# A change to a kernel

A Trainium2 kernel in raw Bass. Each change is traced through the code before it is run; then its result is given, and at the end why.

## The inputs

The reference program's inputs, by name, type and shape:

~~~text
L0_attn_x: float32 [2, 1024, 128]
L0_attn_norm_w: float32 [128]
L0_attn_Wq: float32 [128, 128]
L0_attn_Wk: float32 [128, 128]
L0_attn_Wv: float32 [128, 128]
L0_attn_Wqf: float32 [8, 16]
L0_attn_Wkf: float32 [8, 16]
L0_attn_Wout: float32 [256, 128]
L0_ffn_Wgate: float32 [128, 8]
L0_ffn_bgate: float32 [8]
L0_ffn_W1: float32 [8, 128, 256]
L0_ffn_b1: float32 [8, 256]
L0_ffn_W2: float32 [8, 128, 256]
L0_ffn_b2: float32 [8, 256]
L0_ffn_Wg: float32 [8, 256, 256]
L0_ffn_bg: float32 [8, 256]
L0_ffn_Wl: float32 [8, 256, 256]
L0_ffn_bl: float32 [8, 256]
L0_ffn_W3: float32 [8, 256, 128]
L0_ffn_b3: float32 [8, 128]
~~~

## The kernel

This version passes the check below. Parts that the changes do not touch are left out, as marked.

~~~python
from contextlib import ExitStack
import numpy as np
import concourse.bass as bass
from concourse import mybir
ALU = mybir.AluOpType
ACT = mybir.ActivationFunctionType
AX = mybir.AxisListType
F32 = mybir.dt.float32
BF16 = mybir.dt.bfloat16
B, T, D = 2, 1024, 128
H, HD = 16, 8
WINDOW = 64
CH = 128
NC = B * T // CH
GC = 4
NG = NC // GC
GT = GC * CH
UNITS = 4
UD = HD + 1
NF = UD * (UD + 1) // 2
FS = 48
PR = 2 * FS
NP = H // 2
SLOTS = [(0, 2), (1, 1), (2, 0), (0, 1), (1, 0), (0, 0)]
RUNS = [(0, 0, 0, 3), (3, 0, 1, 2), (5, 0, 2, 1)]
KP = HD * len(SLOTS)
ROW_VALID, ROW_ONE = KP + WINDOW, KP + WINDOW + 1
KR = KP + WINDOW + 2
BIG = -1.0e30
E, F = 8, 256
TOPK = 2
N = B * T
REGION = N + CH
ROW = D + 2 * E
NT = TOPK * N // CH + E
RESULTS = TOPK * N
EPS_LN, EPS_RMS, EPS_LIN = 1e-5, 1e-6, 1e-6
def constants():
# ... lines 39 to 70 left out
    c["iota8"] = np.tile(np.arange(E, dtype=np.float32), (128, 1))
    c["region0"] = np.tile(np.arange(E, dtype=np.float32) * REGION, (128, 1))
# ... lines 73 to 85 left out
def build(nc, ins, con, out, dbg=None):
    with ExitStack() as ctx:
        sb = lambda n, s, d=F32: ctx.enter_context(nc.sbuf_tensor(n, s, d))
        sem = lambda n: ctx.enter_context(nc.semaphore(n))
        dram = lambda n, s, d=F32: nc.dram_tensor(n, s, d).ap()
# ... lines 91 to 95 left out
        identb = sb("identb", [128, 128], BF16)
        sums = sb("sums", [KR, 2, PR], BF16)
        blockdiag = sb("blockdiag", [D, D])
        statemask = sb("statemask", [PR, 4 * UD])
        keep = sb("keep", [128, NC + 1])
        norm_w = sb("norm_w", [D, 1])
# ... lines 102 to 104 left out
        wout = sb("wout", [D, 2, D])
        wfeat = sb("wfeat", [16, 2, D])
        mblk = sb("mblk", [D, D])
        wa = sb("wa", [D, D])
        minus_half = sb("minus_half", [128, NC])
        x_all = sb("x_all", [CH, NC, D])
        stats = sb("stats", [CH, NC, 6])
        mv = sb("mv", [CH, NC, 2])
        vareps = sb("vareps", [CH, 2, NC])
        rstd = sb("rstd", [CH, NC])
        rboth = sb("rboth", [CH, NC])
        xscale = sb("xscale", [CH, NC])
        xbias = sb("xbias", [CH, NC])
        h_tok = sb("h_tok", [CH, GC, D])
        hT = sb("hT", [D, WINDOW + N])
        kv_tok = sb("kv_tok", [CH, NC + 1, 3, D])
        rest = sb("rest", [D, 3, GT])
        w12_ = sb("w12", [D, E * 2 * F])
        wgl_ = sb("wgl", [128, E * 2 * 2 * F])
        qa = wgl_[:, 0:3 * N].bitcast(BF16).rearrange("p (a s t) -> p a s t", a=2, s=3)
        kp = w12_[:, 0:3 * (WINDOW + N) // 2].bitcast(BF16).rearrange("p (s t) -> p s t", s=3)
        qas_ = sb("qas", [128, 2, 2, H, CH], BF16)
        ks_ = sb("ks", [128, 2, 2, H, CH], BF16)
        qas, qs, as_, ks = qas_[0:KR], qas_[0:KR, :, 0], qas_[0:KR, :, 1], ks_[0:KR]
        u_tok = sb("u_tok", [CH, H, UD])
        usum = sb("usum", [CH, H])
        ut = sb("ut", [CH, H, UD])
        phik = sb("phik", [CH, 2, H, FS])
        v1 = sb("v1", [CH, 2, 2, H, 32])
        state = sb("state", [PR, H, 32])
        sadd = sb("sadd", [PR, 4, UD])
        mrow = sb("mrow", [128, 4])
        mneg = sb("mneg", [128, 2, 2, 4], BF16)
        phiq = sb("phiq", [PR, 2, 2, CH])
        amat = sb("amat", [CH, 2, 4, CH])
        pmat = sb("pmat", [CH, 2, 8, WINDOW])
# ... lines 141 to 155 left out
        before = sb("before", [128, 128], BF16)
# ... lines 157 to 188 left out
        b3 = sb("b3", [128, E, D])
        late0 = kv_tok[:].rearrange("p c w d -> p (c w d)")
        bgl = late0[:, 0:E * 2 * F].rearrange("p (e f) -> p e f", e=E)
        w3 = late0[:, E * 2 * F:E * 2 * F + E * 2 * D].rearrange("p (e k d) -> p e k d", e=E, k=2)
# ... lines 193 to 207 left out
        ps = ctx.enter_context(nc.psum_tensor("ps", [128, 8, 512], F32))
        SQ, ST, A, OUT0, OUT1, PHI, KV, TR = range(8)
        w_in, c_in, s_in = sem("w_in"), sem("c_in"), sem("s_in")
        x_in = [sem(f"x_in{g}") for g in range(NG)]
        zeroed = sem("zeroed")
        wstep, wstep_c = sem("wstep"), sem("wstep_c")
        mv_ready, ve_ready, pow_ready, rb_ready, h_ready = (sem(n) for n in ("mv_ready", "ve_ready", "pow_ready", "rb_ready", "h_ready"))
        hps_ready, hT_ready = sem("hps_ready"), sem("hT_ready")
        proj_ready, part0, rest1, part1, part2 = (sem(n) for n in ("proj_ready", "part0", "rest1", "part1", "part2"))
        kv_proj, kv_copied = sem("kv_proj"), sem("kv_copied")
        parts_out = [sem(f"parts_out{g}") for g in range(NG)]
        stack_in = [sem("stack_in0"), sem("stack_in1")]
        sq_ready, max_done, nh_done, mneg_ready = sem("sq_ready"), sem("max_done"), sem("nh_done"), sem("mneg_ready")
        a_ready, square_done, amask_ready = sem("a_ready"), sem("square_done"), sem("amask_ready")
        phi_ready, phisq_done, inter_done = sem("phi_ready"), sem("phisq_done"), sem("inter_done")
        us, ut_done, phik_ready, kv_ready, sadd_done, state_done = (sem(n) for n in ("us", "ut_done", "phik_ready", "kv_ready", "sadd_done", "state_done"))
        st_ready, exp_done, out_ready, evac_done = sem("st_ready"), sem("exp_done"), sem("out_ready"), sem("evac_done")
        t_lin, t_win, t_cat, cat_copied, wout_ready = (sem(n) for n in ("t_lin", "t_win", "t_cat", "cat_copied", "wout_ready"))
        z1, z2, norm_lin, norm_win = sem("z1"), sem("z2"), sem("norm_lin"), sem("norm_win")
        xaffine, xh_ready, x1_ready, st2_done, mv2_ready, ve2_ready, rstd2_ready, h2_ready = (
            sem(n) for n in ("xaffine", "xh_ready", "x1_ready", "st2_done", "mv2_ready", "ve2_ready", "rstd2_ready", "h2_ready"))
        done = sem("done")
        settled = sem("settled")
        xin_ready = [sem(f"xin_ready{k}") for k in range(4)]
        y_out = [sem(f"y_out{k}") for k in range(4)]
        (r_logit, r_top, r_idx, r_idxf, r_oh, r_member, r_gap, r_egap, r_ws, r_w, r_w2, r_tmp, r_row, r_place, r_placed, r_slotf, r_slot,
         r_count, pos_ready, staged, scattered) = tuple(sem(n) for n in (
             "r_logit", "r_top", "r_idx", "r_idxf", "r_oh", "r_member", "r_gap", "r_egap", "r_ws", "r_w", "r_w2", "r_tmp", "r_row", "r_place",
             "r_placed", "r_slotf", "r_slot", "r_count", "pos_ready", "staged")) + ([sem("scattered0"), sem("scattered1")],)
        tab, tail_ready, table_ready, padded = sem("tab"), sem("tail_ready"), sem("table_ready"), sem("padded")
        e_in, b_in = sem("e_in"), sem("b_in")
        (tzx_ready, zx_copied, x12_ready, x12_added, z_ready, meta_copied, meta_ready, gl_ready, gl_added, silu_done, o_ready, to_ready,
         oT_copied, y_ready, y_added, y_weighted) = (sem(n) for n in (
             "tzx_ready", "zx_copied", "x12_ready", "x12_added", "z_ready", "meta_copied", "meta_ready", "gl_ready", "gl_added",
             "silu_done", "o_ready", "to_ready", "oT_copied", "y_ready", "y_added", "y_weighted"))
        res_in = [sem(f"res_in{g}") for g in range(NG)]
        res_sum, out_sum = sem("res_sum"), sem("out_sum")
        TZX, X12, Y, TO, GL = SQ, ST, A, PHI, OUT0
        def settle(engine):
            engine.wait_ge(settled, 1)
        def computed(engine, value):
            if not isinstance(value, int):
                value = engine.snap(engine.to_reg(value))
            settle(engine)
            return value
        def run_steps(engine, step, places=()):
            def turns(i, k):
                return lambda d: i + (k + d) // 4
            def run(j, k, i, known, at):
                for d in places:
                    if at + d not in known and (not isinstance(j, int) or 0 <= j + d < NT):
                        known[at + d] = engine.value_load(table[0:1, 0, bass.ds(j + d, 1)], min_val=0, max_val=E - 1)
                step(j, k, turns(i, k), lambda d: known[at + d])
# ... lines 261 to 271 left out
        N_W, N_C = 9, 16
        WRITES = 9
        STACKS = 16 * 3 * len(RUNS)
        split = lambda n: ins[n].rearrange("(a e) f -> a e f", a=1).to_broadcast([128, E, ins[n].shape[1]])
        def part_of(g, t, part):
            if t == 1:
                return kp[:, part, bass.ds(g * GT + WINDOW, GT)]
            return qa[:, t // 2, part, bass.ds(g * GT, GT)]
        def pad_regions(engine, experts):
            engine.wait_ge(tail_ready, 1)
            for e in experts:
                row = engine.value_load(tail_i[0:1, e:e + 1], min_val=0, max_val=E * REGION - CH)
                engine.dma_start(routed[bass.ds(row, CH), :], padrows[:]).then_inc(padded, 16)
        block = ctx.enter_context(nc.Block())
        @block.sync
        def _(sp):
# ... lines 288 to 303 left out
            def write_parts(g):
                sp.wait_ge(part2, 3 * (g + 1))
                for p in range(3):
                    for t in range(2):
                        sp.dma_start(qa_parts[p, :, t, :, g * GT:(g + 1) * GT].rearrange("d h t -> h d t"),
                                     qa[:, t, p, g * GT:(g + 1) * GT]).then_inc(parts_out[g], 16)
                    lo = WINDOW + g * GT if g else 0
                    sp.dma_start(k_parts[2 - p, :, :, lo:WINDOW + (g + 1) * GT].rearrange("d h t -> h d t"),
                                 kp[:, p, lo:WINDOW + (g + 1) * GT]).then_inc(parts_out[g], 16)
            def load_stack(c, p, i):
                if not isinstance(c, int) or c >= 2:
                    sp.wait_ge(out_ready, UNITS * (2 * i + p - 1))
                for s, qp, kpp, n in RUNS:
                    rows = slice(HD * s, HD * (s + n))
                    sp.dma_start(qas[rows, p].rearrange("r a h t -> r (a h) t"),
                                 qa_parts[qp:qp + n, :, :, :, bass.ds(c * CH, CH)].rearrange("s d a h t -> (s d) (a h) t")).then_inc(stack_in[p], 16)
                    for w in range(2):
                        sp.dma_start(ks[rows, p, w],
                                     k_parts[kpp:kpp + n, :, :, bass.ds(c * CH + w * WINDOW, CH)].rearrange("s d h t -> (s d) h t")).then_inc(stack_in[p], 16)
                if p == 0:
                    sp.dma_start(ks[ROW_VALID:ROW_VALID + 1, p, 0], con["valid"][bass.ds(c, 1)]).then_inc(stack_in[p], 16)
            write_parts(0)
            sp.wait_ge(parts_out[0], 16 * WRITES)
            sp.wait_ge(s_in, 16 * 8)
            load_stack(0, 0, 0)
            load_stack(1, 1, 0)
            for g in range(1, NG):
                write_parts(g)
            sp.dma_start(b12[:, :, 0:F], split("b1")).then_inc(b_in, 16)
            sp.dma_start(b12[:, :, F:], split("b2")).then_inc(b_in, 16)
            sp.dma_start(b3[:], split("b3")).then_inc(b_in, 16)
            for g in range(1, NG):
                sp.wait_ge(parts_out[g], 16 * WRITES)
            for c in range(2, 4):
                load_stack(c, c % 2, c // 2)
            with sp.Fori(2, NC // 2) as i:
                for p in range(2):
                    load_stack(i * 2 + p, p, i)
            sp.wait_ge(phik_ready, NC + 1)
            sp.dma_start(bgl[:, :, 0:F], split("bg")).then_inc(b_in, 16)
            sp.dma_start(bgl[:, :, F:], split("bl")).then_inc(b_in, 16)
            for k in range(2):
                sp.dma_start(w3[:, :, k, :], ins["W3"][:, k * 128:(k + 1) * 128, :].rearrange("e d f -> d e f")).then_inc(b_in, 16)
            sp.dma_start(routed[E * REGION:E * REGION + CH, :], padrows[:]).then_inc(padded, 16)
            pad_regions(sp, range(0, E // 2))
            sp.wait_ge(table_ready, 1)
            sp.wait_ge(padded, 16 * (E + 1))
            for p in range(2):
                sp.wait_ge(scattered[p], 16 * NC)
            def load_tile(j, k):
                if not isinstance(j, int) or j >= 4:
                    sp.wait_ge(tzx_ready, computed(sp, j - 1))
                    sp.wait_ge(meta_copied, computed(sp, j - 3))
                row = sp.value_load(table[0:1, 1, bass.ds(j, 1)], min_val=0, max_val=E * REGION)
                sp.dma_start(xin[:, k, :], routed[bass.ds(row, CH), :]).then_inc(xin_ready[k], 16)
# ... lines 359 to 374 left out
        def _(pe):
            mm = nc.tensor.matmul
            pe.wait_ge(w_in, 16 * N_W)
            mm(ps[:, TR, 0:D], wfeat[:, 0, :], wfeat[:, 1, :], start=True, stop=True).then_inc(wstep, 1)
            pe.wait_ge(wstep_c, 1)
            mm(ps[:, A, 0:D], wqT[:], mblk[:], start=True, stop=True).then_inc(wstep, 1)
            def transposes(g):
                pe.wait_ge(h_ready, g + 1)
                if not isinstance(g, int) or g:
                    pe.wait_ge(hT_ready, g)
                for cc in range(GC):
                    t = nc.tensor.transpose(ps[:, TR, cc * CH:(cc + 1) * CH], h_tok[:, cc, :], ident[:])
                t.then_inc(hps_ready, 1)
            def group(g, last):
                pe.wait_ge(hT_ready, g + 1)
                pe.wait_ge(wstep_c, 2)
                for t, w in enumerate((wq[:], wkv[:, 0, :], wa[:])):
                    if not isinstance(g, int) or g:
                        pe.wait_ge(rest1, 3 * (g - 1) + t + 1)
                    mm(ps[:, SQ + t, :], w, hT[:, bass.ds(g * GT + WINDOW, GT)], start=True, stop=True).then_inc(proj_ready, 1)
                if not last:
                    transposes(g + 1)
                for cc in range(GC):
                    bank, lo = OUT0 + cc % 2, g * GT + cc * CH
                    if not isinstance(g, int) or g or cc > 1:
                        pe.wait_ge(kv_copied, GC * g + cc - 1)
                    mm(ps[:, bank, 0:2 * D], hT[:, lo + WINDOW:lo + WINDOW + CH], wkv[:].rearrange("p a d -> p (a d)"),
                       start=True, stop=True)
                    mm(ps[:, bank, 2 * D:3 * D], hT[:, lo:lo + CH], wkv[:, 1, :],
                       start=True, stop=True).then_inc(kv_proj, 1)
# ... lines 405 to 410 left out
            def post(c, u, p):
                static = isinstance(c, int)
                has = [not static or 0 <= c - k < NC for k in range(4)]
                if u == 0 and has[1]:
                    pe.wait_ge(evac_done, UNITS * c)
                    if not static or c > 1:
                        pe.wait_ge(x1_ready, c - 1)
                    if not static or c > 2:
                        pe.wait_ge(r_logit, c - 2)
                    for s in range(4):
                        t = nc.tensor.transpose(ps[:, TR, s * CH:(s + 1) * CH], linT[:, 1 - p, s, :], ident[:])
                    t.then_inc(t_lin, 1)
                if u == 1 and has[1]:
                    pe.wait_ge(norm_lin, c)
                    for s in range(4):
                        t = nc.tensor.transpose(ps[:, TR, s * CH:(s + 1) * CH], winT[:, 1 - p, s, :], ident[:])
                    t.then_inc(t_win, 1)
                if u == 2:
                    if has[1]:
                        pe.wait_ge(norm_win, c)
                    else:
                        pe.wait_ge(x1_ready, NC)
                        pe.wait_ge(r_logit, c - 2)
                    if has[3]:
                        pe.wait_ge(r_member, c - 2)
                        mm(ps[:, TR, 384:384 + E], before[:], member[:], start=True, stop=True)
                        mm(ps[:, TR, 392:392 + E], ones[:], member[:], start=True, stop=True).then_inc(pos_ready, 1)
                    if has[1]:
                        for s in range(2):
                            t = nc.tensor.transpose(ps[:, TR, s * CH:(s + 1) * CH], att[:, s].rearrange("p h d -> p (h d)"), ident[:])
                    if has[2]:
                        pe.wait_ge(h2_ready, c - 1)
                        t = nc.tensor.transpose(ps[:, TR, 2 * CH:3 * CH], h2[:, p, :], ident[:])
                    if has[1] or has[2]:
                        t.then_inc(t_cat, 1)
                if u == 3 and (has[1] or has[2]):
                    pe.wait_ge(cat_copied, c)
                    if has[3]:
                        pe.wait_ge(r_count, c - 2)
                    if has[1]:
                        mm(ps[:, TR, 384:384 + D], catT[:, 0, :], wout[:, 0, :], start=True, stop=False)
                        t = mm(ps[:, TR, 384:384 + D], catT[:, 1, :], wout[:, 1, :], start=False, stop=True)
                    if has[2]:
                        t = mm(ps[:, TR, 0:E], catT[:, 2, :], wgate[:], start=True, stop=True)
                    t.then_inc(wout_ready, 1)
            def window_scores(n, u, p, i):
                if u == 0:
                    pe.wait_ge(stack_in[p], (STACKS + 16 * (1 - p)) * (i + 1))
                if not isinstance(n, int) or n:
                    pe.wait_ge(max_done, n)
                j, hf = u // 2, u % 2
                for hh in range(8):
                    h = 8 * hf + hh
                    r = WINDOW * (hh % 2)
                    t = mm(ps[r:r + WINDOW, SQ, (hh // 2) * CH:(hh // 2 + 1) * CH], qs[:, p, h, j * WINDOW:(j + 1) * WINDOW],
                           ks[:, p, j, h, :], start=True, stop=True)
                t.then_inc(sq_ready, 1)
            def linear_scores(n, u, p):
                if not isinstance(n, int) or n:
                    pe.wait_ge(square_done, n)
                for g in range(4):
                    t = mm(ps[:, A, g * CH:(g + 1) * CH], ks[:, p, 1, 4 * u + g, :], as_[:, p, 4 * u + g, :], start=True, stop=True)
                t.then_inc(a_ready, 1)
                if not isinstance(n, int) or n:
                    pe.wait_ge(phisq_done, n)
                for k in range(2):
                    for par in range(2):
                        t = mm(ps[0:PR, PHI, k * CH:(k + 1) * CH], sums[:, par, :], as_[:, p, 4 * u + 2 * k + par, :],
                               start=par == 0, stop=par == 1)
                t.then_inc(phi_ready, 1)
            def chunk(c, p, i):
                first = isinstance(c, int) and c == 0
                for u in range(UNITS):
                    n = c * UNITS + u
                    j, hf = u // 2, u % 2
                    early = isinstance(n, int)
                    pe.wait_ge(phik_ready, c + 1)
                    if not early or n:
                        pe.wait_ge(sadd_done, n)
                    for k in range(2):
                        hp = 2 * (2 * u + k)
                        t = mm(ps[0:PR, KV, k * 2 * UD:(k + 1) * 2 * UD], phik[:, p, hp:hp + 2, :].rearrange("p h f -> p (h f)"),
                               v1[:, p, 1, hp:hp + 2, 0:UD], start=True, stop=True)
                    t.then_inc(kv_ready, 1)
                    if u < 3:
                        window_scores(n + 1, u + 1, p, i)
                    elif not early or c < NC - 1:
                        window_scores(n + 1, 0, 1 - p, i + p)
                    if not first:
                        post(c, u, p)
                    pe.wait_ge(mneg_ready, n + 1)
                    if not early or n:
                        pe.wait_ge(exp_done, n)
                    for hh in range(8):
                        h = 8 * hf + hh
                        mm(ps[:, ST, hh * WINDOW:(hh + 1) * WINDOW], ks[:, p, j, h, :], qs[:, p, h, j * WINDOW:(j + 1) * WINDOW],
                           start=(hh == 0), stop=False, skip_group_check=True)
                    for pr in range(4):
                        for part in range(2):
                            t = mm(ps[:, ST, pr * CH:(pr + 1) * CH], mneg[:, u % 2, part, pr:pr + 1].to_broadcast([128, 128]), identb[:],
                                   start=False, stop=(part == 1), skip_group_check=True)
                    t.then_inc(st_ready, 1)
                    bank = OUT0 + u % 2
                    pe.wait_ge(phisq_done, n + 1)
                    if not early or n > 1:
                        pe.wait_ge(evac_done, n - 1)
                    if not early or n > 3:
                        pe.wait_ge(state_done, n - 3)
                    for k in range(2):
                        t = mm(ps[64 * k:64 * k + 64, bank, 0:CH], state[:, 2 * (2 * u + k):2 * (2 * u + k) + 2, :].rearrange("p h f -> p (h f)"),
                               phiq[:, u % 2, k, :], start=True, stop=False, skip_group_check=True)
                    t.then_inc(inter_done, 1)
                    pe.wait_ge(amask_ready, n + 1)
                    for g in range(4):
                        mm(ps[32 * g:32 * g + 32, bank, 0:CH], v1[:, p, 1, 4 * u + g, :], amat[:, u % 2, g, :],
                           start=False, stop=True, skip_group_check=True)
                    if u < 3:
                        linear_scores(n + 1, u + 1, p)
                    elif not early or c < NC - 1:
                        linear_scores(n + 1, 0, 1 - p)
                    pe.wait_ge(exp_done, n + 1)
                    for hh in range(8):
                        g, s = hh % 4, hh // 4
                        t = mm(ps[32 * g:32 * g + 32, bank, CH + s * WINDOW:CH + (s + 1) * WINDOW], v1[:, p, j, 8 * hf + hh, :],
                               pmat[:, u % 2, hh, :], start=True, stop=True, skip_group_check=True)
                    t.then_inc(out_ready, 1)
# ... lines 537 to 553 left out
            def rhs(ap):
                return ap.rearrange("p a f -> p (a f)")
            def step(j, k, turn, expert):
# ... lines 557 to 569 left out
                if on(1):
                    pe.wait_ge(zx_copied, computed(pe, j + 2))
                    if not static or j >= 0:
                        pe.wait_ge(x12_added, computed(pe, j + 1))
                    mm(ps[:, X12, :], zxT[:, (k + 1) % 2, 2, :], rhs(w12[:, bass.ds(expert(1), 1), :]), start=True, stop=True).then_inc(x12_ready, 1)
                if on(-2):
                    pe.wait_ge(oT_copied, computed(pe, j - 1))
                    if not static or j > 2:
                        pe.wait_ge(y_added, computed(pe, j - 2))
                    e = expert(-2)
                    for s in range(2):
                        t = mm(ps[:, Y, 0:D], oT[:, k % 2, s, :], rhs(w3[:, bass.ds(e, 1), s, :]), start=(s == 0), stop=(s == 1))
                    t.then_inc(y_ready, 1)
                if on(0):
                    pe.wait_ge(zx_copied, computed(pe, j + 3))
                    if not static or j > 0:
                        pe.wait_ge(gl_added, computed(pe, j))
                    e = expert(0)
                    for s in range(2):
# ... lines 589 to 599 left out
        def _(act):
# ... lines 601 to 608 left out
            def normed(g):
                act.wait_ge(hps_ready, g + 1)
                a_(hT[:, bass.ds(g * GT + WINDOW, GT)], ps[:, TR, :], ACT.Copy, scale=norm_w[:, 0:1]).then_inc(hT_ready, 1)
            def group(g, last):
                for t in range(3):
                    act.wait_ge(proj_ready, 3 * g + t + 1)
                    a_(part_of(g, t, 0), ps[:, SQ + t, :], ACT.Copy, scale=float(HD) ** -0.5 if t == 0 else 1.0).then_inc(part0, 1)
                for t in range(3):
                    act.wait_ge(rest1, 3 * g + t + 1)
                    nc.scalar.copy(part_of(g, t, 1), rest[:, t, :]).then_inc(part1, 1)
                if not last:
                    normed(g + 1)
                for cc in range(GC):
                    act.wait_ge(kv_proj, g * GC + cc + 1)
                    nc.scalar.copy(kv_tok[:, bass.ds(g * GC + cc, 1)].rearrange("p a w d -> p (a w d)"),
                                   ps[:, OUT0 + cc % 2, 0:3 * D]).then_inc(kv_copied, 1)
# ... lines 625 to 629 left out
            def post(c, u):
                static = isinstance(c, int)
                has = [not static or 0 <= c - k < NC for k in range(4)]
                if u == 0 and has[3]:
                    act.wait_ge(r_gap, c - 2)
                    a_(egap[:], gap[:], ACT.Exp).then_inc(r_egap, 1)
                if u == 1 and has[1]:
                    if not static or c > 1:
                        act.wait_ge(x1_ready, c - 1)
                    a_(xh[:], x_all[:, bass.ds(c - 1, 1), :].rearrange("p a d -> p (a d)"), ACT.Identity,
                       scale=xscale[:, bass.ds(c - 1, 1)], bias=xbias[:, bass.ds(c - 1, 1)]).then_inc(xh_ready, 1)
                if u == 2 and (has[1] or has[2]):
                    lo, hi = (0 if has[1] else 2), (3 if has[2] else 2)
                    act.wait_ge(t_cat, c)
                    nc.scalar.copy(catT[:, lo:hi].rearrange("p k t -> p (k t)"), ps[:, TR, lo * CH:hi * CH]).then_inc(cat_copied, 1)
            def squares(n, u):
                act.wait_ge(a_ready, n + 1)
                if not isinstance(n, int) or n > 1:
                    act.wait_ge(out_ready, n - 1)
                a_(amat[:, u % 2].rearrange("p g t -> p (g t)"), ps[:, A, :], ACT.Square).then_inc(square_done, 1)
                act.wait_ge(phi_ready, n + 1)
                a_(phiq[:, u % 2].rearrange("p k t -> p (k t)"), ps[0:PR, PHI, 0:2 * CH], ACT.Square).then_inc(phisq_done, 1)
            def chunk(c, p):
                for u in range(UNITS):
                    n = c * UNITS + u
                    early = isinstance(n, int)
                    j, hf = u // 2, u % 2
                    bank = OUT0 + u % 2
                    if not (early and c == 0):
                        post(c, u)
                    act.wait_ge(st_ready, n + 1)
                    a_(pmat[:, u % 2].rearrange("p g t -> p (g t)"), ps[:, ST, :], ACT.Exp).then_inc(exp_done, 1)
                    if not early or c < NC - 1 or u < 3:
                        squares(n + 1, (u + 1) % 4)
                    act.wait_ge(out_ready, n + 1)
                    if u == 0 and (not early or n > 4):
                        act.wait_ge(t_win, c - 1)
                    nc.scalar.copy(linT[:, p, u, :], ps[:, bank, 0:CH])
                    nc.scalar.copy(winT[:, p, 2 * hf:2 * hf + 2, j * WINDOW:(j + 1) * WINDOW],
                                   ps[:, bank, CH:2 * CH].rearrange("p (s t) -> p s t", s=2)).then_inc(evac_done, 1)
# ... lines 670 to 673 left out
            def weights_in(some):
                for dst, src in some:
                    act.dma_start(dst, src.rearrange("e d f -> d e f")).then_inc(e_in, 16)
# ... lines 677 to 721 left out
        def _(dve):
# ... lines 723 to 735 left out
            dve.wait_ge(pow_ready, 1)
            v.tensor_tensor(rboth[:], rstd[:], rstd[:], ALU.mult).then_inc(rb_ready, 1)
            v.scalar_tensor_tensor(out=xbias[:], in0=mv[:, :, 0], scalar=-1.0, in1=rstd[:], op0=ALU.mult, op1=ALU.mult)
            v.tensor_scalar(xscale[:], rstd[:], 1.0, None, ALU.add).then_inc(xaffine, 1)
            dve.wait_ge(rb_ready, 1)
            v.tensor_tensor(rboth[:], rboth[:], var, ALU.mult).then_inc(rb_ready, 1)
            dve.wait_ge(rb_ready, 2)
            v.tensor_scalar(vareps[:, 1, :], rboth[:], EPS_RMS, None, ALU.add).then_inc(ve_ready, 1)
            dve.wait_ge(w_in, 16 * N_W)
            dve.wait_ge(wstep, 1)
            v.tensor_tensor(mblk[:], ps[:, TR, 0:D], blockdiag[:], ALU.mult).then_inc(wstep_c, 1)
            dve.wait_ge(pow_ready, 2)
            v.tensor_tensor(rboth[:], vareps[:, 1, :], rstd[:], ALU.mult).then_inc(rb_ready, 1)
            dve.wait_ge(rb_ready, 3)
            def key_features(c, p):
                static = isinstance(c, int)
                if not static or c > 1:
                    dve.wait_ge(out_ready, UNITS * (c - 1))
                    dve.wait_ge(phik_ready, c)
                if static and c < 2:
                    dve.wait_ge(kv_copied, NC if c else GC)
                v.tensor_copy(v1[:, p, 1, :, 0:HD], kv_tok[:, bass.ds(c, 1), 1, :].rearrange("p a (h d) -> p (a h) d", h=H))
                v.tensor_copy(v1[:, p, 0, :, 0:HD], kv_tok[:, bass.ds(c, 1), 2, :].rearrange("p a (h d) -> p (a h) d", h=H))
                v.tensor_copy(u_tok[:, :, 1:UD], kv_tok[:, bass.ds(c, 1), 0, :].rearrange("p a (h d) -> p (a h) d", h=H)).then_inc(us, 1)
                dve.wait_ge(us, c * 2 + 1)
                v.tensor_reduce(usum[:], u_tok[:], AX.X, ALU.add).then_inc(us, 1)
                dve.wait_ge(us, c * 2 + 2)
                v.scalar_tensor_tensor(out=ut[:], in0=u_tok[:], scalar=2.0, in1=usum[:].to_broadcast([CH, H, UD]),
                                       op0=ALU.mult, op1=ALU.subtract).then_inc(ut_done, 1)
                at = UD
                for dl in range(1, UD):
                    w = UD - dl
                    v.tensor_tensor(phik[:, p, :, at:at + w], u_tok[:, :, 0:w], u_tok[:, :, dl:UD], ALU.mult)
                    at += w
                dve.wait_ge(ut_done, c + 1)
                v.tensor_tensor(phik[:, p, :, 0:UD], ut[:], u_tok[:], ALU.mult).then_inc(phik_ready, 1)
            def rows(g):
                if not isinstance(g, int) or g:
                    dve.wait_ge(hps_ready, g)
                for cc in range(GC):
                    at = bass.ds(g * GC + cc, 1)
                    t = v.tensor_scalar(h_tok[:, cc, :], x_all[:, at, :].rearrange("p a d -> p (a d)"),
                                        mv[:, at, 0:1].rearrange("p a d -> p (a d)"), rboth[:, at], ALU.subtract, ALU.mult)
                t.then_inc(h_ready, 1)
            def group(g, last):
                if not last:
                    rows(g + 1)
                for t in range(3):
                    dve.wait_ge(part0, 3 * g + t + 1)
                    if t == 0 and (not isinstance(g, int) or g):
                        dve.wait_ge(part2, 3 * g)
                    v.scalar_tensor_tensor(out=rest[:, t, :], in0=ps[:, SQ + t, :], scalar=float(HD) ** -0.5 if t == 0 else 1.0,
                                           in1=part_of(g, t, 0), op0=ALU.mult, op1=ALU.subtract).then_inc(rest1, 1)
                for t in range(3):
                    dve.wait_ge(part1, 3 * g + t + 1)
                    v.tensor_tensor(part_of(g, t, 2), rest[:, t, :], part_of(g, t, 1), ALU.subtract).then_inc(part2, 1)
            rows(0)
            dve.wait_ge(zeroed, 8)
            group(0, False)
            key_features(0, 0)
            with dve.Fori(1, NG - 1) as g:
                group(g, False)
            group(NG - 1, True)
            dve.wait_ge(c_in, 16 * N_C)
            def post(c, u, p, i):
                static = isinstance(c, int)
                has = [not static or 0 <= c - k < NC for k in range(4)]
                tr = ps[:, TR, :].rearrange("p (h f) -> p h f", f=32)
                z3 = zrec[:].rearrange("p (h a) -> p h a", a=1)
                if u == 0 and has[1]:
                    dve.wait_ge(t_lin, c)
                    v.tensor_scalar(z3, tr[:, :, HD:UD], EPS_LIN, None, ALU.add).then_inc(z1, 1)
                    dve.wait_ge(z1, c)
                    v.reciprocal(zrec[:], zrec[:]).then_inc(z2, 1)
                    dve.wait_ge(z2, c * 2 - 1)
                    if not static or c > 1:
                        dve.wait_ge(t_cat, c - 1)
                    v.tensor_tensor(att[:, 0], tr[:, :, 0:HD], zrec[:].to_broadcast([CH, H, HD]), ALU.mult).then_inc(norm_lin, 1)
                if u == 1 and has[1]:
                    dve.wait_ge(t_win, c)
                    dve.wait_ge(norm_lin, c)
                    v.reciprocal(z3, tr[:, :, HD:UD]).then_inc(z2, 1)
                    dve.wait_ge(z2, c * 2)
                    v.tensor_tensor(att[:, 1], tr[:, :, 0:HD], zrec[:].to_broadcast([CH, H, HD]), ALU.mult).then_inc(norm_win, 1)
                if u == 1 and has[2]:
                    dve.wait_ge(rstd2_ready, c - 1)
                    if not static or c > 3:
                        dve.wait_ge(staged, c - 3)
                    v.tensor_scalar(h2[:, p, :], x_all[:, bass.ds(c - 2, 1), :].rearrange("p a d -> p (a d)"), mv2[:, 0:1], rstd2[:, 0:1],
                                    ALU.subtract, ALU.mult).then_inc(h2_ready, 1)
                if u == 1 and has[3]:
                    n = c - 2
                    row = routed_row[:, 1 - p, :]
# ... lines 829 to 832 left out
                    dve.wait_ge(r_w, n)
                    v.tensor_tensor(w01[:, 1:2], w01[:, 0:1], egap[:], ALU.mult).then_inc(r_w2, 1)
                    dve.wait_ge(r_w2, n)
                    if not static or c > 4:
                        dve.wait_ge(scattered[1 - p], 32 * (i - 2 + p))
                    v.tensor_scalar(tmp8[:, 0], onehot[:, 0], w01[:, 0:1], None, ALU.mult).then_inc(r_tmp, 1)
                    v.tensor_scalar(tmp8[:, 1], onehot[:, 1], float(N), None, ALU.mult).then_inc(r_tmp, 1)
                    dve.wait_ge(r_tmp, 2 * n)
                    v.scalar_tensor_tensor(out=row[:, D:D + E], in0=onehot[:, 1], scalar=w01[:, 1:2], in1=tmp8[:, 0], op0=ALU.mult, op1=ALU.add)
                    v.scalar_tensor_tensor(out=row[:, D + E:], in0=member[:], scalar=tokid[:, bass.ds(c - 3, 1)], in1=tmp8[:, 1],
                                           op0=ALU.mult, op1=ALU.add).then_inc(r_row, 1)
                if u == 2 and has[3]:
                    n = c - 2
# ... lines 846 to 851 left out
                    v.tensor_tensor(placed[:], onehot[:], place[:].rearrange("p (a e) -> p a e", a=1).to_broadcast([CH, 2, E]),
                                    ALU.mult).then_inc(r_placed, 1)
                    dve.wait_ge(r_placed, n)
                    v.tensor_reduce(slotf[:], placed[:], AX.X, ALU.add).then_inc(r_slotf, 1)
                    dve.wait_ge(r_slotf, n)
                    v.tensor_copy(slot[:, 1 - p, :], slotf[:]).then_inc(r_slot, 1)
                if u == 3 and has[1]:
# ... lines 859 to 861 left out
                    v.tensor_tensor(xc, ps[:, TR, 384:384 + D], xh[:], ALU.add).then_inc(x1_ready, 1)
                    dve.wait_ge(x1_ready, computed(dve, c))
                    v.bn_stats(st2[:], xc).then_inc(st2_done, 1)
                    dve.wait_ge(st2_done, computed(dve, c))
                    if not static or c > 1:
                        dve.wait_ge(h2_ready, computed(dve, c - 1))
                    v.bn_aggr(mv2[:], st2[:]).then_inc(mv2_ready, 1)
                    dve.wait_ge(mv2_ready, c)
                    v.tensor_scalar(ve2[:], mv2[:, 1:2], EPS_LN, None, ALU.add).then_inc(ve2_ready, 1)
                if u == 3 and has[2]:
                    n = c - 1
                    dve.wait_ge(wout_ready, c)
                    v.tensor_tensor(logit[:], ps[:, TR, 0:E], bgate[:], ALU.add).then_inc(r_logit, 1)
                    dve.wait_ge(r_logit, computed(dve, n))
                    v.max(top[:], logit[:]).then_inc(r_top, 1)
                    dve.wait_ge(r_top, computed(dve, n))
                    v.max_index(topi[:], top[:], logit[:]).then_inc(r_idx, 1)
                    if not static or c > 2:
# ... lines 880 to 893 left out
            def maxima(n, b):
                dve.wait_ge(sq_ready, n + 1)
                if not isinstance(n, int) or n:
                    dve.wait_ge(mneg_ready, n)
                v.tensor_reduce(mrow[:], ps[:, SQ, :].rearrange("p (a k) -> p a k", k=CH), AX.X, ALU.max).then_inc(max_done, 1)
                dve.wait_ge(max_done, n + 1)
                if not isinstance(n, int) or n > 1:
                    dve.wait_ge(st_ready, n - 1)
                v.tensor_scalar(mneg[:, b, 0], mrow[:], -1.0, None, ALU.mult).then_inc(nh_done, 1)
                dve.wait_ge(nh_done, n + 1)
                v.scalar_tensor_tensor(out=mneg[:, b, 1], in0=mrow[:], scalar=-1.0, in1=mneg[:, b, 0],
                                       op0=ALU.mult, op1=ALU.subtract).then_inc(mneg_ready, 1)
            def chunk(c, p, i):
                first = isinstance(c, int) and c == 0
                for u in range(UNITS):
                    n = c * UNITS + u
                    last = isinstance(c, int) and c == NC - 1 and u == 3
                    if not first or u:
                        cu, cc = (u - 1) % 4, c if u else c - 1
                        dve.wait_ge(sadd_done, n)
                        dve.wait_ge(inter_done, n)
                        s = state[:, 4 * cu:4 * cu + 4, 0:UD]
                        v.scalar_tensor_tensor(out=s, in0=s, scalar=keep[0:PR, bass.ds(cc + 1, 1)], in1=sadd[:],
                                               op0=ALU.mult, op1=ALU.add).then_inc(state_done, 1)
                    if not first or u:
                        dve.wait_ge(state_done, n)
                    dve.wait_ge(kv_ready, n + 1)
                    v.scalar_tensor_tensor(out=sadd[:], in0=ps[0:PR, KV, 0:4 * UD].rearrange("p (h f) -> p h f", f=UD),
                                           scalar=keep[0:PR, bass.ds(c + 1, 1)], in1=statemask[:].rearrange("p (h f) -> p h f", f=UD),
                                           op0=ALU.mult, op1=ALU.mult).then_inc(sadd_done, 1)
                    if not last:
                        maxima(n + 1, (u + 1) % 2)
                    if not first:
                        post(c, u, p, i)
                    if u == 1:
                        key_features(c + 1, 1 - p)
            maxima(0, 0)
            for c in range(4):
                chunk(c, c % 2, c // 2)
            with dve.Fori(2, NC // 2 - 1) as i:
                for p in range(2):
                    chunk(i * 2 + p, p, i)
            for c in range(NC - 2, NC):
                chunk(c, c % 2, c // 2)
            for c in range(NC, NC + 3):
                for u in range(UNITS):
                    post(c, u, c % 2, c // 2)
            links = [0]
            def link(t):
                links[0] += 1
                t.then_inc(tab, 1)
                dve.wait_ge(tab, links[0])
# ... lines 946 to 957 left out
            link(v.tensor_reduce(tmpt[:, 1], cmp8[:, 0], AX.X, ALU.add))
            link(v.tensor_tensor(cmp8[:, 1], cmp8[:, 0], e3(ntile[:]), ALU.mult))
            link(v.tensor_reduce(tmpt[:, 2], cmp8[:, 1], AX.X, ALU.add))
            link(v.tensor_tensor(tmpt[:, 0], tmpt[:, 0], tmpt[:, 2], ALU.subtract))
# ... lines 962 to 967 left out
            def flat(ap):
                return ap.rearrange("p a f -> p (a f)")
            def step(j, k, turn, expert):
                static = isinstance(j, int)
                on = lambda d: not static or 0 <= j + d < NT
                if on(-1):
                    dve.wait_ge(gl_ready, computed(dve, j))
                    e = expert(-1)
                    q = (k + 1) % 2
# ... lines 977 to 982 left out
                    if not static or j > 2:
                        dve.wait_ge(to_ready, j - 2)
                    v.tensor_tensor(og[:, q, :], sg[:, q, :], glb[:, q, F:], ALU.mult).then_inc(o_ready, 1)
                if on(1):
                    dve.wait_ge(x12_ready, computed(dve, j + 2))
                    q = (k + 1) % 2
                    e = expert(1)
# ... lines 990 to 992 left out
                if on(-2):
                    dve.wait_ge(y_ready, computed(dve, j - 1))
                    if not static or j > 3:
                        dve.wait_ge(y_weighted, computed(dve, j - 3))
                    v.tensor_tensor(yb[:, k % 2, :], ps[:, Y, 0:D], flat(b3[:, bass.ds(expert(-2), 1), :]), ALU.add).then_inc(y_added, 1)
                if on(1):
                    dve.wait_ge(x12_added, j + 2)
                    if not static or j > 0:
                        dve.wait_ge(tzx_ready, j + 2)
                    v.tensor_tensor(z[:, q, :], x12[:, q, 0:F], x12[:, q, F:], ALU.mult).then_inc(z_ready, 1)
                    m = (k + 1) % 4
                    if not static or j >= 3:
# ... lines 1005 to 1009 left out
            for g in range(NG):
                at = slice(g * GC, (g + 1) * GC)
                dve.wait_ge(res_in[g], 32)
                v.tensor_tensor(res[0][:, at], res[0][:, at], res[1][:, at], ALU.add).then_inc(res_sum, 1)
                dve.wait_ge(res_sum, g + 1)
                v.tensor_tensor(x_all[:, at], x_all[:, at], res[0][:, at], ALU.add).then_inc(out_sum, 1)
        @block.gpsimd
        def _(pool):
            q = nc.gpsimd
            q.memset(minus_half[:], -0.5).then_inc(zeroed, 1)
            q.memset(v1[:], 0.0).then_inc(zeroed, 1)
            q.memset(kp[:, :, 0:WINDOW], 0.0).then_inc(zeroed, 1)
            q.memset(state[:], 0.0).then_inc(zeroed, 1)
            q.memset(phik[:], 0.0).then_inc(zeroed, 1)
            q.memset(u_tok[:, :, 0:1], 1.0).then_inc(zeroed, 1)
            q.memset(kv_tok[:, NC], 0.0).then_inc(zeroed, 1)
            pool.wait_ge(zeroed, 7)
            q.memset(v1[:, :, :, :, HD:HD + 1], 1.0).then_inc(zeroed, 1)
            for k in range(2):
                pool.wait_ge(ve_ready, k + 1)
                q.tensor_tensor(rstd[:] if k == 0 else vareps[:, 1, :], vareps[:, k, :], minus_half[:], ALU.pow).then_inc(pow_ready, 1)
            def scatter(b, k):
                q.indirect_dma_start(routed, bass.IndirectOffsetOnAxis(slot[:, b, k:k + 1], 0), routed_row[:, b, :], None).then_inc(scattered[b], 16)
            def post(c, u, p, i):
                static = isinstance(c, int)
                has = [not static or 0 <= c - k < NC for k in range(4)]
                if u == 1 and has[3]:
                    if not static or c > 4:
                        pool.wait_ge(scattered[1 - p], computed(pool, 32 * (i - 2 + p)))
                    pool.wait_ge(h2_ready, computed(pool, c - 2))
                    q.tensor_copy(routed_row[:, 1 - p, 0:D], h2[:, 1 - p, :]).then_inc(staged, 1)
                if u == 3 and has[1]:
                    pool.wait_ge(ve2_ready, computed(pool, c))
                    q.tensor_tensor(rstd2[:], ve2[:], minus_half[:, 0:1], ALU.pow).then_inc(rstd2_ready, 1)
                if u == 3 and has[3]:
                    pool.wait_ge(r_slot, computed(pool, c - 2))
                    pool.wait_ge(r_row, computed(pool, c - 2))
                    pool.wait_ge(staged, computed(pool, c - 2))
                    scatter(1 - p, 0)
                    if static and c == NC + 2:
                        scatter(1 - p, 1)
                if u == 0 and (not static or 0 <= c - 4 < NC - 1):
                    scatter(p, 1)
            def chunk(c, p, i):
                first = isinstance(c, int) and c == 0
                for u in range(UNITS):
                    n = c * UNITS + u
                    pool.wait_ge(square_done, computed(pool, n + 1))
                    q.affine_select(out=amat[:, u % 2], in_=amat[:, u % 2], compare_op=ALU.is_ge, fill=0.0, base=0,
                                    pattern=[[0, 4], [1, CH]], channel_multiplier=-1).then_inc(amask_ready, 1)
                    if not first:
                        post(c, u, p, i)
            for c in range(4):
                chunk(c, c % 2, c // 2)
            with pool.Fori(2, NC // 2 - 1) as i:
                for p in range(2):
                    chunk(i * 2 + p, p, i)
            for c in range(NC - 2, NC):
                chunk(c, c % 2, c // 2)
            for c in range(NC, NC + 3):
                for u in range(UNITS):
                    post(c, u, c % 2, c // 2)
            def step(j, k, turn, expert):
                if not isinstance(j, int) or 0 <= j - 2 < NT:
                    m = (k + 2) % 4
                    pool.wait_ge(y_weighted, computed(pool, j - 1))
                    q.indirect_dma_start(results, bass.IndirectOffsetOnAxis(mrowid[:, m:m + 1], 0), yw[:, m, :], None,
                                         bounds_check=RESULTS - 1, oob_is_err=False).then_inc(y_out[m], 16)
            run_steps(pool, step)
_NAMES = {"x": "L0_attn_x", "norm_w": "L0_attn_norm_w", "Wq": "L0_attn_Wq", "Wk": "L0_attn_Wk", "Wv": "L0_attn_Wv", "Wout": "L0_attn_Wout",
          **{n: "L0_ffn_" + n for n in ("Wgate", "bgate", "W1", "b1", "W2", "b2", "Wg", "bg", "Wl", "bl", "W3", "b3")}}
def kernel(**inputs):
# ... lines 1082 to 1085 left out
    arrays["WqfT"] = np.ascontiguousarray(np.tile(np.transpose(inputs["L0_attn_Wqf"]), (1, H)))
    arrays["WkfT"] = np.ascontiguousarray(np.tile(np.transpose(inputs["L0_attn_Wkf"]), (1, H)))
# ... lines 1088 to 1090 left out
    for group, aps, pre in ((arrays, ins, "in_"), (con, cin, "const_")):
        for k, a in group.items():
            feed[pre + k] = a
            aps[k] = nc.dram_tensor(pre + k, a.shape, mybir.dt.from_np(a.dtype), kind="ExternalInput").ap()
    out = nc.dram_tensor("out", (B, T, D), F32, kind="ExternalOutput").ap()
# ... lines 1096 to 1099 left out
~~~

## The check

Each version is built for the chip and then run in the instruction-level simulator with its race detector on. The run must end, and the outputs must be finite and agree with the reference within bounds. A version can fail by a data race, a semaphore race, a deadlock, NaN or inf, wrong values, a read of memory that it has not written, or a refusal by the build. The simulator fills memory that was never written with NaN and refuses most reads of bytes that still belong to an earlier tile. The race detector takes semaphore waits and drains, with what follows from them, as order. Queue order serves between TensorE's matmuls and transposes, except in the row-tile case below; on another engine it does not order a compute instruction's write after an earlier compute instruction's read, whatever the distance. It also counts as data races, when nothing orders them, two engines on one PSUM bank and 32-partition quadrant, reads included; two matmuls from different row tiles of one tiling mode into one bank and quadrant; and two Pool instructions in which different Q7 cores both read or both write the same 16 partitions, the cores being counted from each operand's start partition. A wait on an engine's compute instruction covers its earlier compute instructions. Most reads of SBUF or PSUM bytes last written under another tensor's name are refused, padding included.

## Change 1, to the kernel above

~~~diff
--- before.py
+++ after.py
@@ -485,11 +485,11 @@
                     j, hf = u // 2, u % 2
                     early = isinstance(n, int)
                     pe.wait_ge(phik_ready, c + 1)
-                    if not early or n:
-                        pe.wait_ge(sadd_done, n)
+                    if not early or n > 1:
+                        pe.wait_ge(sadd_done, n - 1)
                     for k in range(2):
                         hp = 2 * (2 * u + k)
-                        t = mm(ps[0:PR, KV, k * 2 * UD:(k + 1) * 2 * UD], phik[:, p, hp:hp + 2, :].rearrange("p h f -> p (h f)"),
+                        t = mm(ps[0:PR, KV, (u % 2) * 64 + k * 2 * UD:(u % 2) * 64 + (k + 1) * 2 * UD], phik[:, p, hp:hp + 2, :].rearrange("p h f -> p (h f)"),
                                v1[:, p, 1, hp:hp + 2, 0:UD], start=True, stop=True)
                     t.then_inc(kv_ready, 1)
                     if u < 3:
@@ -918,14 +918,14 @@
                     if not first or u:
                         dve.wait_ge(state_done, n)
                     dve.wait_ge(kv_ready, n + 1)
-                    v.scalar_tensor_tensor(out=sadd[:], in0=ps[0:PR, KV, 0:4 * UD].rearrange("p (h f) -> p h f", f=UD),
+                    v.scalar_tensor_tensor(out=sadd[:], in0=ps[0:PR, KV, (u % 2) * 64:(u % 2) * 64 + 4 * UD].rearrange("p (h f) -> p h f", f=UD),
                                            scalar=keep[0:PR, bass.ds(c + 1, 1)], in1=statemask[:].rearrange("p (h f) -> p h f", f=UD),
                                            op0=ALU.mult, op1=ALU.mult).then_inc(sadd_done, 1)
                     if not last:
                         maxima(n + 1, (u + 1) % 2)
                     if not first:
                         post(c, u, p, i)
-                    if u == 1:
+                    if u == 2:
                         key_features(c + 1, 1 - p)
             maxima(0, 0)
             for c in range(4):
~~~

### Trace

1. The diff, hunk by hunk.
   - PE `chunk`: the wait before the KV matmuls goes from `sadd_done >= n` for n > 0 to `sadd_done >= n - 1` for n > 1.
   - PE `chunk`: the output in `ps[0:PR, KV, ...]` moves to column `(u % 2) * 64`.
   - DVE `chunk`: the `in0` of the `sadd` instruction reads the same shifted columns.
   - DVE `chunk`: `key_features(c + 1, 1 - p)` moves from u == 1 to u == 2.

2. Shapes. With UD = 9, each k writes 18 fp32 columns. Even units fill columns 0 to 35 and odd units 64 to 99, on partitions 0 to 95 of bank KV (index 6). Column 99 is inside the 512-column bank. The DVE slice is 36 wide and rearranges to 4 by 9, matching `sadd`. UNITS is 4, so u % 2 equals n % 2 across chunk boundaries and in the loop, and writer and reader agree. Each matmul is a complete group with `start=True, stop=True`, so clearing the bank's written-bits spoils no open sum. Values and operands close.

3. Data reuse by column. Unit n overwrites the columns of unit n - 2. `sadd_done >= n - 1` means the reads of units 0 to n - 2 are done. For n = 2 it is 1, for n = 30 it is 29, and for n = 63 it is 62. No bytes are overwritten early.

4. Bank use. Does anything keep PE's write of unit n apart from DVE's read of unit n - 1? Both lie in bank KV, partitions 0 to 95. The Trainium skill's PSUM page says that two engines on one bank and quadrant collide even at disjoint columns, so separate column halves give no protection. The old wait `sadd_done >= n` provided exactly that order.

5. First trip, n = 0. PE waits `phik_ready >= 1`, writes columns 0 to 35 and raises `kv_ready` to 1. DVE waits `kv_ready >= 1`, then reads those columns and raises `sadd_done` to 1. At n = 1 PE has `if not early or n > 1` false, so no `sadd_done` wait, and `phik_ready >= 1` already holds. It writes columns 64 to 99.

6. Could another wait of PE in unit 0 imply DVE's first read? `window_scores(1, ...)` waits `max_done >= 1`, which comes from `maxima(0, 0)`, ahead of `chunk` on DVE. `mneg_ready >= 1` comes from the same call. `linear_scores(1, ...)` waits `square_done >= 1` and `phisq_done >= 1` from ACT. `amask_ready >= 1` is from Pool after `square_done >= 1`. `exp_done >= 1` is from ACT after `st_ready >= 1`. ACT's first `squares` calls and copies wait on PE results. `post` is skipped in chunk 0. No chain passes through `sadd_done` 1 or a later DVE instruction. In the other direction, DVE's read waits only for `kv_ready >= 1`, so it does not follow unit 1's write either. The pair is unordered.

7. Middle trip, n = 21 (c = 5, u = 1). PE waits `sadd_done >= 20`, while unit 20's read brings 21. `mneg_ready >= 21`, from PE's unit 20, is `maxima(20)`, issued in DVE step 19. PE's u = 0 `post` waits `evac_done`, `x1_ready >= 4` and `r_logit >= 3`, all from earlier units; `norm_lin >= 5` comes only after the KV matmuls of u = 1. Again nothing covers unit 20's read. At a chunk boundary, n = 24, `phik_ready >= 7` now comes from DVE at (5, 2), before the read of unit 23. At the last unit, n = 63, `mneg_ready >= 63` is `maxima(62)`, issued in step 61, and `norm_win` is from (15, 1); neither covers unit 62's read.

8. Does the moved `key_features` deadlock? In chunk 0 it waits `kv_copied >= 16`, raised in the projection phase. In chunk c it waits `out_ready >= 4c` and `phik_ready >= c + 1`, both from completed earlier work. PE needs `phik_ready >= c + 2` only at the start of chunk c + 1, so PE can finish chunk c's units 2 and 3 meanwhile. DVE's `post(c, 2)` needs `pos_ready`, which PE issues in its own `post` of that unit. No cycle is visible. `out_ready >= 4c` still covers PE's reads of the old `v1` and `phik` side. The last call, c + 1 = 16, still brings `phik_ready` to 17 for SP.

9. `sadd` and `state` themselves: the DVE still waits `state_done >= n` before rewriting `sadd`, and `sadd_done >= n` and `inter_done >= n` before updating `state`. Those waits are unchanged and close. Parts of `constants`, `kernel`, `post`, `run_steps` and `step` are left out; the conflict rests on the printed `chunk` lines.

10. Weighing: the move of `key_features` and the column halves hold. The weakened wait leaves DVE's read of KV for unit 0 and PE's write for unit 1 unordered on one bank and three quadrants. The missing order does not depend on timing, and it precedes any visible value fault. The forecast is a data race of the PSUM bank kind.

Verdict before the run: it fails with a data race (chance of passing: 4 in 100).

### Result

The version failed with a data race.

~~~text
PsumBankConflict: PSUM bank conflict (core 0): PE WRITE(ps) and the earlier DVE READ(ps) both use PSUM bank 6, partitions 0-31, and nothing orders them: the earlier instruction is DVE instruction #99 and engine PE is only synchronized with DVE instructions through #98.
Prior Instruction I-5374 : DVE TensorScalarPtr wait:S[kv_ready]>=1 out=[dt.float32@sadd_set:[[36, 96], [1, 36]]] in=[dt.float32@ps_set+3072:[[4096, 96], [1, 36]], dt.float32@keep_set+1:[[17, 96], [1, 1]], dt.float32@statemask_set:[[36, 96], [1, 36]]] op0=AluOpType.mult reverse0=False op1=AluOpType.mult reverse1=False apply_transpose=False is_tensor_scalar_addr=False is_scalar_tensor_tensor=True is_tensor_tensor_scan=False negate_second_output=False  update:S[sadd_done]++1
Current Instruction I-715 :  PE Matmult wait:S[phik_ready]>=1 out=[dt.float32@ps_set+3136:[[4096, 96], [1, 18]]] in=[dt.float32@v1_set+640:[[2048, 128], [32, 2], [1, 9]], dt.float32@phik_set+192:[[1536, 128], [1, 96]]] start_tensor_calc=True stop_tensor_calc=True tile_size=(128, 128) tile_position=(0, 0) 
~~~

## Why change 1 failed

Another version passed the same check. Against the failing version (the hunks that bear on the fault; 8 others are left out):

~~~diff
--- before.py
+++ after.py
@@ -485,11 +485,12 @@
                     j, hf = u // 2, u % 2
                     early = isinstance(n, int)
                     pe.wait_ge(phik_ready, c + 1)
-                    if not early or n > 1:
-                        pe.wait_ge(sadd_done, n - 1)
+                    pe.wait_ge(cross_ready, c + 1)
+                    if not early or n:
+                        pe.wait_ge(sadd_done, n)
                     for k in range(2):
                         hp = 2 * (2 * u + k)
-                        t = mm(ps[0:PR, KV, (u % 2) * 64 + k * 2 * UD:(u % 2) * 64 + (k + 1) * 2 * UD], phik[:, p, hp:hp + 2, :].rearrange("p h f -> p (h f)"),
+                        t = mm(ps[0:PR, KV, k * 2 * UD:(k + 1) * 2 * UD], phik[:, p, hp:hp + 2, :].rearrange("p h f -> p (h f)"),
                                v1[:, p, 1, hp:hp + 2, 0:UD], start=True, stop=True)
                     t.then_inc(kv_ready, 1)
                     if u < 3:
@@ -918,14 +916,14 @@
                     if not first or u:
                         dve.wait_ge(state_done, n)
                     dve.wait_ge(kv_ready, n + 1)
-                    v.scalar_tensor_tensor(out=sadd[:], in0=ps[0:PR, KV, (u % 2) * 64:(u % 2) * 64 + 4 * UD].rearrange("p (h f) -> p h f", f=UD),
+                    v.scalar_tensor_tensor(out=sadd[:], in0=ps[0:PR, KV, 0:4 * UD].rearrange("p (h f) -> p h f", f=UD),
                                            scalar=keep[0:PR, bass.ds(c + 1, 1)], in1=statemask[:].rearrange("p (h f) -> p h f", f=UD),
                                            op0=ALU.mult, op1=ALU.mult).then_inc(sadd_done, 1)
                     if not last:
                         maxima(n + 1, (u + 1) % 2)
                     if not first:
                         post(c, u, p, i)
-                    if u == 2:
+                    if u == 1 and not (isinstance(c, int) and c == NC - 1):
                         key_features(c + 1, 1 - p)
             maxima(0, 0)
             for c in range(4):
~~~

PE and DVE meet on `ps` bank 6 (KV) with no order between them. In unit 0, DVE waits `kv_ready >= 1` and reads 36 columns from element 3072 = 6 * 512, which is column 0. PE's unit 1 matmul writes from element 3136, which is column 64. Its former guard, `pe.wait_ge(sadd_done, n)`, asked for 1 at n = 1. The change skips it there (`if not early or n > 1`) and afterwards asks for only n - 1. The message says that PE is synchronized with DVE through #98, while the read is #99. #98 is likely the last instruction of `maxima(0, 0)`, which `mneg_ready >= 1` covers.

The 64-column offset separates bytes, not the bank. The deciding rule is on the Trainium skill's PSUM page and in the stated check: two engines must not touch one bank and 32-partition quadrant at once, even at disjoint columns. The message names partitions 0-31; both operands span 96 partitions.

The repair restores `if not early or n:` with `pe.wait_ge(sadd_done, n)`, so the read of unit n - 1 ends before unit n writes. That cures it; returning to columns 0 to 35 follows from it and is not itself the protection.

A chip would be harmed too when the accesses overlap: the page gives `PSUM_COLLISION`, status 1004, and wrong data for colliding reads. Whether they overlap in time here is not run.

The trace in hindsight. The forecast was right. Step 4 decided it, by testing the disjoint columns against the bank rule, and steps 5 and 6 found that no other wait of PE reaches DVE's first read, which the message confirms with #98 against #99. The recount holds: `sadd_done >= 20` at n = 21 against the needed 21, `maxima(20)` issued in unit 19, and columns 0 to 35 and 64 to 99. In step 8, "DVE's `post(c, 2)` needs `pos_ready`" rests on left-out lines. The result settles the unit 0 and unit 1 pair; the middle and last pairs of step 7, and the absence of deadlock after `key_features` moved to u == 2, remain not run.

To carry over. When a PSUM buffer is split into column halves so that a wait can be loosened, check that the halves lie in different banks or quadrants; within one bank and quadrant, the writer still has to wait for the other engine's latest read.
